# A change to a kernel

A Trainium2 kernel in raw Bass. Each change is traced through the code before it is run; then its result is given, and at the end why.

## The inputs

The reference program's inputs, by name, type and shape:

~~~text
x: float32 [3125, 256]
src: int32 [50000]
dst: int32 [50000]
edge_attr_128: float32 [50000, 128]
edge_type_8: int32 [50000]
edge_weight: float32 [50000]
node_vec1: float32 [3125, 1]
node_vec1_n2: float32 [3125, 1]
L0_gnn_W1: float32 [256, 256]
L0_gnn_al1: float32 [4, 64]
L0_gnn_ar1: float32 [4, 64]
L0_gnn_W2: float32 [256, 256]
L0_gnn_al2: float32 [4, 64]
L0_gnn_ar2: float32 [4, 64]
L1_gnn_z_in: float32 [512, 256]
L1_gnn_z_out: float32 [512, 256]
L1_gnn_W_cent: float32 [1, 256]
L1_gnn_b_cent: float32 [256]
L1_gnn_W_vor: float32 [1, 256]
L1_gnn_b_vor: float32 [256]
L1_gnn_W_sum: float32 [128, 256]
L1_gnn_b_sum: float32 [256]
L2_gnn_weight: float32 [8, 8192]
L3_gnn_c1_w1: float32 [256, 256]
L3_gnn_c1_b1: float32 [256]
L3_gnn_c1_w2: float32 [256, 256]
L3_gnn_c1_b2: float32 [256]
L3_gnn_c1_g: float32 [256]
L3_gnn_c1_b: float32 [256]
L3_gnn_bn1_g: float32 [256]
L3_gnn_bn1_b: float32 [256]
L3_gnn_c2_w1: float32 [256, 256]
L3_gnn_c2_b1: float32 [256]
L3_gnn_c2_w2: float32 [256, 256]
L3_gnn_c2_b2: float32 [256]
L3_gnn_c2_g: float32 [256]
L3_gnn_c2_b: float32 [256]
L3_gnn_bn2_g: float32 [256]
L3_gnn_bn2_b: float32 [256]
~~~

## The kernel

This version passes the check below. Parts that the changes do not touch are left out, as marked.

~~~python
from contextlib import ExitStack
import concourse.bass as bass
from concourse import mybir
ALU = mybir.AluOpType
ACT = mybir.ActivationFunctionType
AX = mybir.AxisListType
F32 = mybir.dt.float32
I32 = mybir.dt.int32
BF16 = mybir.dt.bfloat16
U8 = mybir.dt.uint8
P = 128
N = 3125
E = 50000
D = 256
HEADS = 4
HD = D // HEADS
KD = D // P
AD = 128
RELS = 8
NT = -(-N // P)
NP = NT * P
EC = -(-E // P) + 1
EP = EC * P
HC = EC // 2
PAIRS = EC // 2
T = PAIRS + NT - 1
UB = PAIRS // 2
RING = 28
RELEASE = 3
TURN = 20
NHOT = 4
LAG = 2
PAD_NODE = NP - 1
BIG = 1.0e30
LN_EPS = 1e-5
BN_EPS = 1e-5
W_GAT = D + HEADS + 1
DX = D + 2 * HEADS
AW = 130
ARING = 64
ALOAD = 4
GROUP = 7
GROUPS = HC // GROUP
LOOKS = EC // 4
ARENA = 9860
assert HC == PAIRS and HC + NT - 1 == T and HC % GROUP == 0 and HC % ALOAD == 0 and EC % 4 == 0
assert PAIRS % RING == 0 and T % TURN == 0 and UB <= P and ARING >= NT - 1 + 2 * ALOAD
class Signal:
    def __init__(self, sem):
        self.sem = sem
        self.at = 0
def gnn_program(nc, t, out):
    life = ExitStack()
    def sb(name, shape, dt=F32, scope=None):
        return (scope or life).enter_context(nc.sbuf_tensor(name, shape, dt))
    def psum(name, shape, dt=F32, scope=None):
        return (scope or life).enter_context(nc.psum_tensor(name, shape, dt))
    phase_sems = []
    def sem(name):
        phase_sems.append(nc.alloc_semaphore(name))
        return phase_sems[-1]
    def lasting_sem(name):
        return life.enter_context(nc.semaphore(name))
    def end_phase():
        nc.clear_and_free_semaphores(phase_sems)
        phase_sems.clear()
        nc.all_engine_barrier()
    def dram(name, shape, dt=F32):
        return nc.dram_tensor(name, shape, dt, kind="Internal").ap()
# ... lines 70 to 74 left out
    lo_d = dram("lo_d", [2, EC, P], BF16)
    attr_d = dram("attr_d", [2 * HC * P, AW])
    acc = sb("acc", [P, NT, W_GAT])
    acc_a = sb("acc_a", [P, NT, AW - 1])
    ident = sb("ident", [P, P])
    before = sb("before", [P, P])
# ... lines 81 to 102 left out
    class Steps:
        def __init__(self, tag, scope, gat, attr=None, signals=sem):
# ... lines 105 to 110 left out
            if attr is not None:
# ... lines 112 to 115 left out
                self.attr_landed = [signals(f"{tag}_attr_landed{k}") for k in range(4)]
            self.landed = [r.at for r in pair_landed]
            for r in pair_landed:
                r.at += 32 * (PAIRS // RING)
    def gather_pairs(pool, g, table, index, ring):
        for u in range(PAIRS):
            if u >= RING:
                pool.wait_ge(g.slot_free, u - RING + 1 + RELEASE)
            for j in range(2):
                pool.indirect_dma_start(
                    out=ring[:, u % RING, j, 0:D], out_offset=None, in_=table,
                    in_offset=bass.IndirectOffsetOnAxis(ap=index[:, u, j:j + 1], axis=0),
                ).then_inc(pair_landed[u % RING].sem, 16)
# ... lines 129 to 150 left out
    def load_sorted_attr(sp, g, half, aring):
        rows = attr_d[half * HC * P:(half + 1) * HC * P, :].rearrange("(p c) f -> p c f", p=P)
        n = HC // ALOAD
        for q in range(n + 1):
            if q < n:
                if q >= ARING // ALOAD:
                    sp.wait_ge(g.attr_done, NHOT + ALOAD * (q + 1) - ARING + NT - 1)
                at = ALOAD * q % ARING
                sp.dma_start(aring[:, at:at + ALOAD, :], rows[:, ALOAD * q:ALOAD * (q + 1), :])\
                  .then_inc(g.attr_landed[q % 4], 16)
            if q:
                sp.wait_ge(g.attr_landed[(q - 1) % 4], 16 * ((q - 1) // 4 + 1))
                sp.sem_inc(g.attr_ready, ALOAD)
        sp.sem_inc(g.attr_ready, NT)
# ... lines 165 to 183 left out
        def make_attr_hot(s, k, slot):
            dve.wait_ge(g.attr_done, s + 1)
            dve.wait_ge(g.attr_ready, s + 1)
            dve.tensor_scalar(hot_a[:, k % NHOT, :], lane[:, :],
                              aring[:, slot, AW - 1:AW],
                              minus_tile[:, g.attr, bass.ds(s, 1)], ALU.subtract, ALU.is_equal)\
               .then_inc(g.attr_hot_made, 1)
        def add_step(s, k, tile):
            dve.wait_ge(g.step_done, s + (NHOT + 1))
            dve.wait_ge(g.added, s + NHOT)
            dve.tensor_tensor(acc[:, tile, 0:g.width], acc[:, tile, 0:g.width],
                              ps[k % NHOT][:, 0:g.width], ALU.add).then_inc(g.added, 1)
        def add_attr(s, k, tile):
            dve.wait_ge(g.attr_done, s + (NHOT + 1))
            dve.wait_ge(g.attr_added, s + NHOT)
            dve.tensor_tensor(acc_a[:, tile, :], acc_a[:, tile, :], ps_a[k % NHOT][:, 0:AW - 1],
                              ALU.add).then_inc(g.attr_added, 1)
        def at_tile(q):
            dve.reg_alu(main_tile, regs[q], 31, ALU.bitwise_and)
            return dve.snap(main_tile, min_val=0, max_val=NT - 1)
        def at_attr_tile(q):
            dve.reg_alu(attr_tile, regs[q], 5, ALU.logical_shift_right)
            dve.reg_alu(attr_tile, attr_tile, 31, ALU.bitwise_and)
            return dve.snap(attr_tile, min_val=0, max_val=NT - 1)
        def at_attr_slot(q):
            dve.reg_alu(attr_slot, regs[q], 10, ALU.logical_shift_right)
            return dve.snap(attr_slot, min_val=0, max_val=ARING - 1)
        def turn(i, first=False):
            dve.reg_load(regs, tiles[row:row + 1, bass.ds(TURN * i, TURN)])
            for k in range(TURN):
                s = TURN * i + k
                make_hot(s, k)
                if g.attr is not None:
                    make_attr_hot(s, k, at_attr_slot(k))
                if not first or k >= LAG:
                    add_step(s - LAG, k + TURN - LAG, at_tile(k))
                    if g.attr is not None:
                        add_attr(s - LAG, k + TURN - LAG, at_attr_tile(k))
# ... lines 222 to 270 left out
                def _(pool):
                    gather_pairs(pool, g, table, index, ring)
                @block.scalar
                def _(act):
                    ready_pairs(act, tag, g, ring)
                @block.vector
                def _(dve):
                    dve.memset(acc[:, :, 0:D], 0.0)
                    dve.drain()
                    add_steps(dve, tag, g, hot, ps, acc)
                @block.tensor
                def _(pe):
                    multiply_steps(pe, tag, g, ring, hot, ps)
# ... lines 284 to 308 left out
    QC = EC // 4
    def carve(area, at, shape, dt=F32):
        size = 1
        for n in shape:
            size *= n
        size //= 2 if dt == BF16 else 1
        flat = area[:, at:at + size]
        flat = flat if dt == F32 else flat.bitcast(dt)
        names = " ".join("abcd"[:len(shape)])
        return flat.rearrange(f"p ({names}) -> p {names}", **dict(zip("abcd", shape))) if len(shape) > 1 else flat
# ... lines 319 to 323 left out
    x_early = carve(ring_flat, 0, (NT, D))
    mk = carve(ring_flat, 6400, (NT, HC), BF16)
    running = carve(ring_flat, 8850, (NT, HC))
    loT = carve(ring_flat, 13750, (8, P), BF16)
    src_i = carve(e_flat, 0, (EC,), I32)
    dst_i = carve(e_flat, EC, (3, EC), I32)
    low_i = carve(ex_flat, 0, (2, EC), I32)
    low_f = carve(ex_flat, 2 * EC, (2, EC))
    pos = masks[:, 0:4 * HC].bitcast(F32)
    pos_i = masks[:, 4 * HC:12 * HC].bitcast(I32).rearrange("p (q j) -> p q j", q=2)
    enc_l = masks[0:4, 4096:4096 + 4 * NP].bitcast(F32)
    enc_r = masks[0:4, 4096 + 4 * NP:4096 + 4 * NP + 8 * D].bitcast(F32)
    consts_i = masks[:, 4 * HC:4 * HC + 4 * (T + 1)].bitcast(I32)
    rows_i = carve(acc_flat, 0, (3, 2, 2 * P), I32)
    rows_f = carve(acc_flat, 1536, (4, 2, 2 * P))
# ... lines 339 to 351 left out
    ROWS_AT = 2 * EC * HEADS
# ... lines 353 to 370 left out
    sigb = carve(arena_flat, ARING * AW, (3, 2 * D))
    term_rows = term_d.rearrange("(n p) f -> n p f", p=P)
    pk = wide
    ps = [banks[k] for k in range(NHOT)]
    ps_a = [wide[k // 2][:, k % 2, :] for k in range(NHOT)]
    p_rank = wide[1][:, 1, :]
    p_lo = [wide[0][:, k, :] for k in range(2)]
    p_last = wide[1][:, 0, :]
    p_weight, p_attr = wide[0][:, 0, :], wide[0][:, 1, :]
    attr_v = t["attr"].rearrange("(p j) f -> p j f", p=P)
    feat_rows = feat_d.rearrange("(n p) f -> n p f", p=P)
    mid_rows = mid_d.rearrange("(n p) f -> n p f", p=P)
    weights = [(t["L0_gnn_W1"], t["L0_gnn_al1"], t["L0_gnn_ar1"]),
               (t["L0_gnn_W2"], t["L0_gnn_al2"], t["L0_gnn_ar2"])]
    s_consts, s_ready, s_src, s_srcf, s_ids, s_last_load, s_edge_rows, s_w, s_low = (
        sem(x) for x in ("constants_int", "constants_ready", "src_load", "src_floats", "ids_load", "last_load", "rows_load",
                         "projection_load", "lo_written"))
    s_x = [sem(f"x_load{k}") for k in range(5)]
    s_enc_zero, s_enc_in, s_enc, s_sig, s_term = (
        sem(x) for x in ("enc_zeroed", "enc_load", "encoded", "sigmoids", "terms_added"))
    term_stored = [sem(f"term_stored{k}") for k in range(3)]
    staged = [sem(f"staged{k}") for k in range(2)]
    scattered = [sem(f"scattered{k}") for k in range(2)]
    s_total, s_prefix, s_pos, s_int, s_lot, s_loc = (
        sem(x) for x in ("rank_total", "rank_prefix", "attr_places", "ints", "lo_turned", "lo_copied"))
    s_stats, s_root, s_scale, s_wx, s_row, s_turn, s_turned, s_proj, s_feat = (
        sem(x) for x in ("ln0_stats", "ln0_root", "ln0_scale", "projection_ready", "row_made", "row_turned",
                         "turn_copied", "projected", "feat_copied"))
    stored = [sem(f"feat_stored{k}") for k in range(5)]
    kept = [sem(f"mid_stored{k}") for k in range(3)]
    s_mul, s_neg, s_exp, s_tab, s_ones = (
        sem(x) for x in ("rows_divided", "rows_negated", "rows_raised", "table_ready", "ones_column"))
    s_src_hot, s_dst_hot, s_abs, s_look, s_pick, s_sum = (
        [sem(f"{x}{l}") for l in range(2)]
        for x in ("src_hot", "dst_hot", "dst_apart", "looked_up", "picked", "summed"))
    lo_ready = [[sem(f"lo_ready{l}_{k}") for k in range(4)] for l in range(2)]
    s_e, s_l1, s_l2, s_tr, s_ex, s_exw, s_rows, s_xt = (
        sem(x) for x in ("scores", "edge_columns", "carries", "columns_turned", "raised", "weights_written",
                         "weight_rows", "weights_turned"))
    s_sp, s_cmp, s_tiles, s_expand, s_expanded, s_rel, s_rt, s_acol, s_abound, s_acmp, s_atile = (
        sem(x) for x in ("last_spread", "steps_cmp", "steps_tile", "steps_expand", "steps_expanded", "steps_rel",
                         "steps_turned", "attr_columns", "attr_bounds", "attr_cmp", "attr_tiles"))
    steps = [Steps(f"ga{l}", gat, True, l) for l in range(2)]
    def wait_from(eng, signal, value):
        if value > 0:
            eng.wait_ge(signal, value)
    def stage_attr(sp, g):
        if g >= 2:
            sp.wait_ge(scattered[g % 2], 16 * GROUP * (g // 2))
        sp.dma_start(abuf[:, g % 2, :, 0:AD], attr_v[:, GROUP * g:GROUP * (g + 1), :]).then_inc(staged[g % 2], 16)
        sp.wait_ge(s_srcf, 1)
        sp.dma_start(abuf[:, g % 2, :, AW - 1], src_f[:, GROUP * g:GROUP * (g + 1)],
                     allow_slow_non_contiguous=True).then_inc(staged[g % 2], 16)
    def load_weights(sp, l):
        w, al, ar = weights[l]
        sp.dma_start(wx[:, :, 0:D], w.rearrange("(c p) m -> p c m", p=P)).then_inc(s_w, 16)
        for q, a in enumerate((al, ar)):
            sp.dma_start(aa[:, q, :], a.rearrange("h d -> (h d)").unsqueeze(0).to_broadcast([P, D]))\
              .then_inc(s_w, 16)
    def sp_weights(sp, l, first):
        for g in range(first, GROUPS):
            stage_attr(sp, GROUPS * l + g)
        if l == 0:
            for g in range(2):
                stage_attr(sp, GROUPS + g)
        sp.wait_ge(s_sum[l], LOOKS + 2)
        for k in range(2):
            sp.wait_ge(scattered[k], 16 * GROUP * (GROUPS // 2) * (l + 1))
        load_sorted_attr(sp, steps[l], l, aring)
    def pool_scatter(pool, l):
        pool.wait_ge(s_pos, l + 1)
        for g in range(GROUPS * l, GROUPS * (l + 1)):
            at = GROUP * g
            pool.wait_ge(staged[g % 2], 32 * (g // 2 + 1))
            for k in range(GROUP):
                pool.indirect_dma_start(
                    out=attr_d, in_=abuf[:, g % 2, k, :], in_offset=None,
                    out_offset=bass.IndirectOffsetOnAxis(ap=attr_pos[:, at + k:at + k + 1], axis=0),
                ).then_inc(scattered[g % 2], 16)
    def rank_half(dve, h):
        at = h * HC
        flat, mk_flat = running.rearrange("p n j -> p (n j)"), mk.rearrange("p n j -> p (n j)")
        dve.tensor_tensor(mk, tile_no[:, :].unsqueeze(2).to_broadcast([P, NT, HC]),
                          hi_f[:, 0, at:at + HC].unsqueeze(1).to_broadcast([P, NT, HC]), ALU.is_equal)
        dve.drain()
        dve.tensor_tensor_scan(flat, ones[:, 0:1].to_broadcast([P, NT * HC]), mk_flat, 0.0, ALU.mult, ALU.add)
        dve.drain()
        dve.tensor_copy(total[:, 0:1], running[:, 0, HC - 1:HC])
        dve.tensor_tensor(total[:, 1:NT], running[:, 1:NT, HC - 1], running[:, 0:NT - 1, HC - 1], ALU.subtract)
        dve.drain()
        dve.tensor_tensor(offset[:, :], total[:, :], running[:, :, HC - 1], ALU.subtract).then_inc(s_total, 1)
        dve.wait_ge(s_prefix, h + 1)
        dve.tensor_copy(col_f[0:NT, h:h + 1], p_rank[0:NT, 64:65])
        dve.tensor_tensor_scan(ends[:, :], ones[:, 0:1].to_broadcast([P, NT]), p_rank[:, 32:32 + NT], 0.0,
                               ALU.mult, ALU.add)
        dve.drain()
        dve.tensor_tensor(offset[:, :], offset[:, :], ends[:, :], ALU.add)
        dve.drain()
        dve.tensor_tensor(offset[:, :], offset[:, :], p_rank[:, 32:32 + NT], ALU.subtract)
        dve.drain()
        dve.scalar_tensor_tensor(out=offset[:, :], in0=offset[:, :], scalar=-1.0, in1=p_rank[:, 0:NT],
                                 op0=ALU.add, op1=ALU.add)
        dve.drain()
        for n in range(NT):
            dve.scalar_tensor_tensor(out=running[:, n, :], in0=running[:, n, :], scalar=offset[:, n:n + 1],
                                     in1=mk[:, n, :], op0=ALU.add, op1=ALU.mult)
        dve.drain()
        dve.reduce_sum(pos[:, :], running.rearrange("p n j -> p j n"), AX.X)
        dve.drain()
        dve.tensor_copy(pos_i[:, 0, :], pos[:, :])
        dve.drain()
        dve.tensor_scalar(pos_i[:, 1, :], pos_i[:, 0, :], 7, None, ALU.logical_shift_right)
        dve.drain()
        dve.tensor_scalar(pos_i[:, 0, :], pos_i[:, 0, :], P - 1, None, ALU.bitwise_and)
        dve.tensor_scalar(pos[:, :], pos_i[:, 1, :], float(h * HC * P), None, ALU.add)
        dve.drain()
        dve.scalar_tensor_tensor(out=attr_pos[:, at:at + HC], in0=pos_i[:, 0, :], scalar=float(HC),
                                 in1=pos[:, :], op0=ALU.mult, op1=ALU.add).then_inc(s_pos, 1)
    def rank_prefix(pe, h):
        pe.wait_ge(s_total, h + 1)
        pe.matmul(p_rank[:, 0:NT], before[:, :], total[:, :], start=True, stop=True)
        pe.matmul(p_rank[:, 32:32 + NT], ones[:, :], total[:, :], start=True, stop=True)
        pe.matmul(p_rank[0:NT, 64:65], total[:, :], ones[:, 0:1], start=True, stop=True).then_inc(s_prefix, 1)
    def first_norm(dve):
        for n in range(NT):
            if n % 5 == 0:
                dve.wait_ge(s_x[n // 5], 16)
            dve.bn_stats(stats[:, n, :], x_early[:, n, :])
        dve.drain()
        for n in range(NT):
            dve.bn_aggr(mv[:, n, :], stats[:, n, :])
        dve.drain()
        dve.tensor_scalar(rstd[:, :], mv[:, :, 1], LN_EPS, None, ALU.add).then_inc(s_stats, 1)
        dve.wait_ge(s_root, 1)
        dve.reciprocal(rstd[:, :], rstd[:, :])
        dve.drain()
        dve.scalar_tensor_tensor(out=shift[:, :], in0=mv[:, :, 0], scalar=-1.0, in1=rstd[:, :],
                                 op0=ALU.mult, op1=ALU.mult).then_inc(s_scale, 1)
    def fold_attention(dve, l):
        dve.wait_ge(s_w, 48 * (l + 1))
        for q in range(2):
            dve.tensor_tensor(prod, wx[:, :, 0:D], aa[:, q, :].unsqueeze(1).to_broadcast([P, KD, D]), ALU.mult)
            dve.drain()
            dve.reduce_sum(wx[:, :, D + HEADS * q:D + HEADS * (q + 1)],
                           prod.rearrange("p c (h d) -> p c h d", h=HEADS), AX.X)
            dve.drain()
        dve.sem_inc(s_wx, 1)
    def step_tables(dve):
# ... lines 519 to 532 left out
        dve.drain()
        dve.tensor_scalar(col_f[0:NT, :], col_i[0:NT, :], HC - 1, None, ALU.min)
        dve.drain()
        dve.tensor_scalar(bound[0:NT, 2:4], col_f[0:NT, :], part[0:NT, :], None, ALU.add)
# ... lines 537 to 601 left out
    def spread_tables(pe):
# ... lines 603 to 609 left out
        pe.wait_ge(s_turned, NT)
        pe.wait_ge(s_feat, NT)
        for q in range(2):
            for b in range(2):
                for j in range(2):
                    at = (2 * b + j) * UB
                    last = pe.transpose(banks[q][:, at:at + UB], rows_f[0:UB, q + 1, b, j * P:(j + 1) * P],
                                        ident[0:UB, 0:UB])
        last.then_inc(s_rt, 1)
# ... lines 619 to 636 left out
    def pe_project(pe, l):
        pe.wait_ge(s_wx, l + 1)
        for n in range(NT + 1):
# ... lines 640 to 648 left out
            if n >= 1:
                k = n - 1
                pe.wait_ge(s_turned, NT * l + k + 1)
                wait_from(pe, s_feat, NT * l + k - 1)
                for c in range(KD):
                    last = pe.matmul(banks[2 + k % 2][:, 0:DX], turned[:, k % 2, c * P:(c + 1) * P],
                                     wx[:, c, :], start=(c == 0), stop=(c == KD - 1))
                last.then_inc(s_proj, 1)
    def copy_turned(eng, copy, l, n):
        eng.wait_ge(s_turn, NT * l + n + 1)
        wait_from(eng, s_proj, NT * l + n - 1)
        copy(turned[:, n % 2, :], banks[n % 2][:, 0:D]).then_inc(s_turned, 1)
    def copy_feat(act, l, n):
        act.wait_ge(s_proj, NT * l + n + 1)
        wait_from(act, stored[n % 5], 16 * (5 * l + n // 5))
        act.copy(stage[:, n % 5, :], banks[2 + n % 2][:, 0:D])
        act.copy(el_er[:, :, n], banks[2 + n % 2][:, D:DX]).then_inc(s_feat, 1)
    def store_feat(act, l, n):
        act.wait_ge(s_feat, NT * l + n + 1)
        act.dma_start(feat_rows[n, :, :], stage[:, n % 5, :]).then_inc(stored[n % 5], 16)
    def act_first_project(act):
# ... lines 670 to 719 left out
    def make_masks(dve):
        dve.drain()
        part_of = EC // 14
        for q in range(2):
            for c in range(14):
                r = slice(part_of * c, part_of * (c + 1))
                dve.tensor_tensor(mask[:, r, q * NT:(q + 1) * NT],
                                  tile_no[:, :].unsqueeze(1).to_broadcast([P, part_of, NT]),
                                  hi_f[:, q, r].unsqueeze(2).to_broadcast([P, part_of, NT]), ALU.is_equal)
        dve.drain()
    def act_look(act, l):
        def load(c, k):
            for q in range(2):
                act.dma_start(lo[:, k, q, :], lo_d[q, bass.ds(4 * c, 4), :].rearrange("j p -> (j p)")
                              .unsqueeze(0).to_broadcast([P, 4 * P])).then_inc(lo_ready[l][k], 16)
        def group(c, i, k, more):
            if more:
                act.wait_ge(s_src_hot[l], c + 1)
                act.wait_ge(s_abs[l], c + 1)
                load(c + 3, (k + 3) % 4)
            act.wait_ge(lo_ready[l][k], 32 * i + 32)
            act.activation(apart[:, k % 2, :], lo[:, k, 1, :], ACT.Abs, bias=minus_part[:, 0:1])\
               .then_inc(s_abs[l], 1)
            act.wait_ge(s_abs[l], c + 2)
            act.wait_ge(s_look[l], c + 1)
            act.activation(looked[:, k % 2, 1, :], apart[:, k % 2, :], ACT.Relu, scale=-1.0,
                           bias=ones[:, 0:1]).then_inc(s_dst_hot[l], 1)
# ... lines 747 to 752 left out
        for k in range(3):
            load(k, k)
        turns = LOOKS // 4 - 1
        with act.Fori(0, turns) as i:
            for k in range(4):
                group(4 * i + k, i, k, True)
        for c in range(4 * turns, LOOKS):
            group(c, c // 4, c % 4, c + 3 < LOOKS)
    def dve_look(dve, l):
        flat = el_er[:, :, :].rearrange("p q n -> p (q n)")
        dve.wait_ge(s_feat, NT * (l + 1))
        for k in range(5):
            dve.wait_ge(stored[k], 16 * 5 * (l + 1))
# ... lines 766 to 778 left out
        dve.sem_inc(s_pick[l], 2)
        dve.sem_inc(s_sum[l], 2)
        def one_hot(c, i, k):
            dve.wait_ge(lo_ready[l][k], 32 * i + 32)
            dve.wait_ge(s_look[l], c + 1)
            dve.tensor_scalar(looked[:, k % 2, 0, :], lo[:, k, 0, :], part[:, 0:1], None, ALU.is_equal)\
               .then_inc(s_src_hot[l], 1)
        def pick(c, k):
            dve.wait_ge(s_look[l], c + 3)
            dve.wait_ge(s_sum[l], c + 1)
            dve.tensor_tensor(
                cand[:, k % 2, :, :, :],
                pk[k % 2][:, :, :].rearrange("p b (s x) -> p (b s) x", x=P)[:, :, 0:HEADS * NT]
                .rearrange("p s (h n) -> p s h n", h=HEADS),
                mask[:, bass.ds(4 * c, 4), :].rearrange("p j (q n) -> p (j q) n", q=2).unsqueeze(2)
                .to_broadcast([P, 8, HEADS, NT]), ALU.mult).then_inc(s_pick[l], 1)
        def add_up(c, k):
            dve.wait_ge(s_pick[l], c + 3)
            dve.tensor_reduce(e[:, bass.ds(4 * c, 4), :],
                              cand[:, k % 2, :, :, :].rearrange("p (j q) h n -> p j h q n", q=2),
                              AX.XY, ALU.add).then_inc(s_sum[l], 1)
        one_hot(0, 0, 0)
        one_hot(1, 0, 1)
        with dve.Fori(0, LOOKS // 4) as i:
            for k in range(4):
                pick(4 * i + k, k)
                one_hot(4 * i + k + 2, i + (k + 2) // 4, (k + 2) % 4)
                add_up(4 * i + k, k)
        for c in range(LOOKS // 4 * 4, LOOKS):
            pick(c, c % 4)
            add_up(c, c % 4)
    def pe_look(pe, l):
        def group(c, k):
# ... lines 812 to 814 left out
            for j in range(4):
                for q in range(2):
                    at = (2 * j + q) % 4 * P
                    for piece in range(3):
                        last = pe.matmul(pk[k % 2][:, j // 2, at:at + HEADS * NT],
                                         looked[:, k % 2, q, j * P:(j + 1) * P],
                                         tab[:, piece, q * HEADS * NT:(q + 1) * HEADS * NT],
# ... lines 822 to 826 left out
        pe.sem_inc(s_look[l], 2)
        with pe.Fori(0, LOOKS // 4) as i:
            for k in range(4):
                group(4 * i + k, k)
        for c in range(LOOKS // 4 * 4, LOOKS):
            group(c, c % 4)
    def dve_softmax(dve, l):
        dve.wait_ge(s_sum[l], LOOKS + 2)
        dve.scalar_tensor_tensor(out=e[:, :, :], in0=e[:, :, :], scalar=0.2, in1=e[:, :, :],
                                 op0=ALU.mult, op1=ALU.max)
# ... lines 837 to 872 left out
        dve.memset(acc_flat[:, 0:ROWS_AT], 0.0)
        dve.memset(acc_flat[:, ROWS_AT + 4 * P * HEADS:NT * W_GAT], 0.0)
        for n in range(4):
            b, j = n // 2, n % 2
            dve.wait_ge(s_xt, 4 * l + n + 1)
            dve.tensor_copy(exC[:, b * UB:(b + 1) * UB, j, :],
                            banks[n][:, 0:HEADS * UB].rearrange("p (h u) -> p u h", h=HEADS))
        dve.memset(acc_flat[:, ROWS_AT:ROWS_AT + 4 * P * HEADS], 0.0)
        dve.drain()
        dve.sem_inc(s_exc, 1)
    def pe_softmax(pe, l):
        for way in range(2):
            pe.wait_ge(s_l1, 2 * l + way + 1)
            pe.transpose(banks[0][0:HEADS, 0:P], edge_col[:, 0:HEADS], ident[:, :])
            pe.transpose(banks[0][0:HEADS, P:2 * P], edge_col[:, HEADS:2 * HEADS], ident[:, :])\
              .then_inc(s_tr, 1)
            pe.wait_ge(s_l2, 2 * l + way + 1)
            pe.transpose(banks[1][:, 0:HEADS], carry[:, 2, :], ident[0:HEADS, 0:HEADS]).then_inc(s_tr, 1)
        pe.wait_ge(s_rows, 16 * (l + 1))
        for n in range(4):
            b, j = n // 2, n % 2
            for h in range(HEADS):
                last = pe.transpose(banks[n][:, h * UB:(h + 1) * UB],
                                    rows[0:UB, b, :].rearrange("u (j q h) -> u j h q", j=2, h=HEADS)[:, j, h, :],
                                    ident[0:UB, 0:UB])
            last.then_inc(s_xt, 1)
    def act_softmax(act, l):
        act.wait_ge(s_e, l + 1)
        act.activation(e[:, :, :], e[:, :, :], ACT.Exp).then_inc(s_ex, 1)
        act.wait_ge(s_ex, l + 1)
        act.dma_start(weight_d.rearrange("e (q h) -> (e q) h", h=HEADS).rearrange("(p j) h -> p (j h)", p=P),
                      e[:, :, :].rearrange("p j h -> p (j h)")).then_inc(s_exw, 16)
        act.wait_ge(s_exw, 16 * (l + 1))
        act.dma_start(rows[0:UB, :, :], weight_d.rearrange("(b u) f -> u b f", b=2)).then_inc(s_rows, 16)
    s_made, s_exc = sem("tables_made"), sem("weights_in_place")
    with nc.Block() as block:
        @block.sync
        def _(sp):
            sp.dma_start(src_i, t["src"].rearrange("(p j) -> p j", p=P)).then_inc(s_src, 16)
            for g in range(2):
                stage_attr(sp, g)
            for q in range(3):
                sp.dma_start(dst_i[:, q, :], t["dst_ext"][q:q + EP].rearrange("(p j) -> p j", p=P))\
                  .then_inc(s_ids, 16)
            for k in range(5):
                sp.dma_start(x_early[:, 5 * k:5 * k + 5, :],
                             t["x"].rearrange("(n p) f -> p n f", p=P)[:, 5 * k:5 * k + 5, :])\
                  .then_inc(s_x[k], 16)
            sp.wait_ge(s_enc_zero, 1)
            for q, name in enumerate(("cent", "ones", "vor", "ones")):
                sp.dma_start(enc_l[q:q + 1, :], t[name].unsqueeze(0)).then_inc(s_enc_in, 16)
            for q, (w, b) in enumerate((("L1_gnn_W_cent", "L1_gnn_b_cent"), ("L1_gnn_W_vor", "L1_gnn_b_vor"))):
                sp.dma_start(enc_r[2 * q:2 * q + 1, q * D:(q + 1) * D], t[w]).then_inc(s_enc_in, 16)
                sp.dma_start(enc_r[2 * q + 1:2 * q + 2, q * D:(q + 1) * D], t[b].unsqueeze(0)).then_inc(s_enc_in, 16)
            load_weights(sp, 0)
            sp.dma_start(last_i[0:1, :], t["dst"].rearrange("(u p) -> u p", p=2 * P)[:, 2 * P - 1].unsqueeze(0),
                         allow_slow_non_contiguous=True).then_inc(s_last_load, 16)
            for q, name in enumerate(("dst", "src", "type")):
                sp.dma_start(rows_i[0:UB, q, :, :], t[name].rearrange("(b u e) -> u b e", b=2, e=2 * P))\
                  .then_inc(s_edge_rows, 16)
            sp.dma_start(rows_f[0:UB, 3, :, :], t["weight"].rearrange("(b u e) -> u b e", b=2, e=2 * P))\
              .then_inc(s_edge_rows, 16)
            for n in range(NT):
                sp.wait_ge(s_term, n + 1)
                sp.dma_start(term_rows[n, :, :], sigb[:, n % 3, 0:D]).then_inc(term_stored[n % 3], 16)
            for q in range(2):
                for c in range(4):
                    sp.wait_ge(s_loc, 4 * q + c + 1)
                    sp.dma_start(lo_d[q, c * QC:(c + 1) * QC, :], loT[0:QC, 4 * q + c, :]).then_inc(s_low, 16)
            sp_weights(sp, 0, 2)
            for g in range(2, 4):
                stage_attr(sp, GROUPS + g)
            sp.wait_ge(steps[0].step_done, T + NHOT)
            sp.wait_ge(steps[0].attr_done, T + NHOT)
            load_weights(sp, 1)
            sp_weights(sp, 1, 4)
            for k in range(3):
                sp.wait_ge(kept[k], 16 * (9 if k == 0 else 8))
        @block.gpsimd
        def _(pool):
            pool.iota(consts_i[:, 0:T], pattern=[[1, T]], base=0, channel_multiplier=0)
            pool.iota(consts_i[:, T:T + 1], pattern=[[0, 1]], base=0, channel_multiplier=1).then_inc(s_consts, 1)
            pool.memset(enc_r, 0.0).then_inc(s_enc_zero, 1)
            pool.memset(ones[:, :], 1.0)
            pool.memset(ident[:, :], 0.0)
            pool.memset(before[:, :], 1.0)
            pool.memset(upto[:, :], 1.0)
            pool.drain()
            pool.affine_select(out=ident[:, :], in_=ident[:, :], compare_op=ALU.not_equal, fill=1.0,
                               base=0, pattern=[[-1, P]], channel_multiplier=1)
            pool.affine_select(out=before[:, :], in_=before[:, :], compare_op=ALU.is_gt, fill=0.0,
                               base=0, pattern=[[1, P]], channel_multiplier=-1)
            pool.affine_select(out=upto[:, :], in_=upto[:, :], compare_op=ALU.is_ge, fill=0.0,
                               base=0, pattern=[[1, P]], channel_multiplier=-1).then_inc(s_ready, 1)
            pool.memset(abuf[:, :, :, AD:AD + 1], 1.0)
            pool.memset(acc_a[:, :, :], 0.0).then_inc(s_ready, 1)
            for n in range(NT):
                pool.wait_ge(s_sig, n + 1)
                pool.tensor_tensor(sigb[:, n % 3, 0:D], sigb[:, n % 3, 0:D], sigb[:, n % 3, D:2 * D], ALU.add)\
                    .then_inc(s_term, 1)
            pool.wait_ge(s_ready, 2)
            pool_scatter(pool, 0)
            for k in range(5):
                pool.wait_ge(stored[k], 16 * 5)
            pool.wait_ge(s_made, 1)
            pool.memset(ring[:, :, :, W_GAT - 1:W_GAT], 1.0).then_inc(s_ones, 1)
            gather_pairs(pool, steps[0], feat_d, srcC, ring)
            pool_scatter(pool, 1)
            for k in range(5):
                pool.wait_ge(stored[k], 16 * 10)
            gather_pairs(pool, steps[1], feat_d, srcC, ring)
        @block.scalar
        def _(act):
            for n in range(NT):
                act.wait_ge(s_enc, n + 1)
                wait_from(act, term_stored[n % 3], 16 * (n // 3))
                act.activation(sigb[:, n % 3, :], banks[n % 2][:, :], ACT.Sigmoid).then_inc(s_sig, 1)
            act_first_project(act)
            act_look(act, 0)
            act_softmax(act, 0)
            act.wait_ge(s_exc, 1)
            act.wait_ge(s_ones, 1)
            ready_pairs(act, "ga0", steps[0], ring)
            act_second_project(act)
            act_look(act, 1)
            act_softmax(act, 1)
            act.wait_ge(s_exc, 2)
            ready_pairs(act, "ga1", steps[1], ring)
        @block.vector
        def _(dve):
            dve.wait_ge(s_consts, 1)
            dve.tensor_copy(step_no[:, :], consts_i[:, 0:T])
            dve.tensor_copy(lane[:, :], consts_i[:, 0:P])
            dve.tensor_copy(part[:, :], consts_i[:, T:T + 1])
            dve.tensor_copy(tile_no[:, :], consts_i[:, 0:NT])
            dve.wait_ge(s_src, 16)
            dve.tensor_scalar(low_i[:, 0, :], src_i, 7, None, ALU.logical_shift_right)
            dve.tensor_copy(src_f[:, :], src_i).then_inc(s_srcf, 1)
            dve.drain()
            dve.tensor_scalar(minus_part[:, :], part[:, :], -1.0, None, ALU.mult)
            dve.tensor_copy(hi_f[:, 0, :], low_i[:, 0, :])
            dve.drain()
            dve.wait_ge(s_ready, 2)
            rank_half(dve, 0)
            dve.wait_ge(s_ids, 48)
            for q, ids in enumerate((src_i, dst_i[:, 1, :])):
# ... lines 1019 to 1078 left out
    X = sb("X", [P, NT, D])
    HB = sb("HB", [P, NT, D])
    def middle():
# ... lines 1082 to 1086 left out
        s_att, s_neg, s_exp, s_norm, s_ln, s_root, s_shift, s_h, s_used, s_h2 = (
            sem(x) for x in ("mid_att", "mid_neg", "mid_exp", "mid_moments", "mid_logs", "mid_roots", "mid_shifts",
                             "mid_first", "mid_terms_used", "mid_second"))
        s_at, s_atc, s_sum, s_u, s_ht, s_htc, s_rel, s_rc = (
            sem(x) for x in ("mid_attr_turned", "mid_attr_copied", "mid_attr_projected", "mid_sum_taken",
                             "mid_turned", "mid_turn_copied", "mid_related", "mid_rel_copied"))
        s_rst = [sem(f"mid_rel_stored{k}") for k in range(4)]
        GROUPS_OF = [(0, 1), (1, 5), (5, 10), (10, 15), (15, 20), (20, 25)]
        SUB = D // 8
        NST = 4
        with ExitStack() as scope:
# ... lines 1098 to 1110 left out
            move = sb("mid_shift", [P, 3, 2], scope=scope)
            at = sb("mid_at", [P, 2, P], scope=scope)
            ht = sb("mid_ht", [P, 2, D], scope=scope)
            blocks = sb("mid_blocks", [P, KD, RELS, P], scope=scope)
# ... lines 1115 to 1122 left out
            def load_group(sp, c):
                r = slice(*GROUPS_OF[c])
                sp.dma_start(HB[:, r, :], h1_rows[:, r, :]).then_inc(s_in[c], 16)
                sp.dma_start(X[:, r, :], x_rows[:, r, :]).then_inc(s_in[c], 16)
            def load_terms(sp, n):
                if n >= 6:
                    sp.wait_ge(s_used, n - 5)
                sp.dma_start(term[:, n % 6, :], term_rows[n, :, :]).then_inc(s_term[n % 6], 16)
            with nc.Block() as block:
# ... lines 1132 to 1177 left out
                def _(pe):
                    pe.wait_ge(s_w, 32)
                    for i in range(NT + 9):
# ... lines 1181 to 1186 left out
                        if 0 <= n < NT:
                            pe.wait_ge(s_atc, n + 1)
                            pe.matmul(p_attr[n % 2][:, P:P + D], at[:, n % 2, :], wsum[:, :],
                                      start=True, stop=True).then_inc(s_sum, 1)
                        n = i - 6
                        if 0 <= n < NT:
# ... lines 1193 to 1212 left out
                def _(act):
                    def copy_related(n, q):
                        c, g = q // 2, q % 2
                        act.wait_ge(s_rel, 4 * n + q + 1)
                        act.copy(stage[:, n % NST, 4 * g:4 * g + 4, c * P:(c + 1) * P],
                                 p_rel[q][:, :].rearrange("p (r o) -> p r o", r=4)).then_inc(s_rc, 1)
                    act.preload_act_table_set("natural_log_exp_and_others")
                    for i in range(NT + 9):
# ... lines 1221 to 1238 left out
                        if i < NT:
                            act.wait_ge(s_at, i + 1)
                            if i >= 2:
                                act.wait_ge(s_sum, i - 1)
                            act.copy(at[:, i % 2, :], p_attr[i % 2][:, 0:P]).then_inc(s_atc, 1)
                        n = i - 8
                        if 0 <= n < NT:
# ... lines 1246 to 1266 left out
                def _(dve):
# ... lines 1268 to 1278 left out
                    for i in range(NT + 9):
# ... lines 1280 to 1308 left out
                        if 0 <= n < NT:
                            dve.wait_ge(s_sum, n + 1)
                            dve.scalar_tensor_tensor(out=u[:, n % 2, :], in0=bsum[:, :],
                                                     scalar=acc_a[:, n, AD:AD + 1],
# ... lines 1313 to 1345 left out
    def tail():
        convs = ("c1", "c2")
        CH = [(4 * r, min(4 * r + 4, NT)) for r in range(-(-NT // 4))]
        NR = len(CH)
        WIDTHS = [min(N, b * P) - a * P for a, b in CH]
# ... lines 1351 to 1353 left out
        AT = ring_flat[:, 0:KD * NP].rearrange("p (c n) -> p c n", c=KD)
        G = ring_flat[:, KD * NP:2 * KD * NP].rearrange("p (c n) -> p c n", c=KD)
# ... lines 1356 to 1378 left out
        s_at, s_ata, s_atd, s_p, s_g, s_coef, s_sqrt, s_n1, s_n2 = (
            [sem(f"t_{tag}_{x}") for tag in convs]
            for x in ("turned", "even_copied", "odd_copied", "convolved", "evicted", "coefs", "sqrt", "normed",
                      "normed_again"))
        s_back, s_sum, s_out = sem("t_back"), sem("t_out_sum"), sem("t_out_ready")
        s_fin = [sem(f"t_out_stored{k}") for k in range(5)]
        def wait_from(eng, signal, value):
            if value > 0:
                eng.wait_ge(signal, value)
        def sp_store_feat(sp, z):
            for n in range(NT):
                sp.wait_ge(s_relu, NT * z + n + 1)
                sp.dma_start(feat_rows[n, :, :], stage[:, n % 5, :]).then_inc(stored[n % 5], 16)
        def act_rectify(act, z, n):
            act.wait_ge(s_bias, NT * z + n + 1)
            act.activation(stage[:, n % 5, :], stage[:, n % 5, :], ACT.Relu).then_inc(s_relu, 1)
        def dve_bias(dve, z, n):
            dve.wait_ge(s_proj, NT * z + n + 1)
            wait_from(dve, stored[n % 5], 16 * (5 * z + n // 5))
            dve.tensor_tensor(stage[:, n % 5, :], pf[n % 2][:, 0:D], b1[:, z, :], ALU.add).then_inc(s_bias, 1)
        def pe_project(pe, z, n, source):
            wait_from(pe, s_bias, NT * z + n - 1)
            for c in range(KD):
                last = pe.matmul(pf[n % 2][:, 0:D], source(c), W1[:, z, c, :], start=(c == 0), stop=(c == KD - 1))
            last.then_inc(s_proj, 1)
# ... lines 1404 to 1436 left out
        def pe_normalise(pe):
            for n in range(NT + 1):
                if n < NT:
                    pe.wait_ge(s_norm, n + 1)
                    wait_from(pe, s_htc, n - 1)
                    for c in range(KD):
                        last = pe.transpose(pt[n % 2][:, c * P:(c + 1) * P], HB[:, n, c * P:(c + 1) * P], ident[:, :])
                    last.then_inc(s_ht, 1)
                if n >= 1:
                    pe.wait_ge(s_htc, n)
                    pe_project(pe, 0, n - 1, lambda c: ht[:, (n - 1) % 2, c * P:(c + 1) * P])
        def pe_convolve(pe, z):
            def chunk(r):
                a0, a1 = CH[r]
                pe.wait_ge(s_ata[z], -(-a1 // 2))
                pe.wait_ge(s_atd[z], a1 // 2)
                for c in range(KD):
                    if r:
                        pe.wait_ge(s_g[z], KD * (r - 1) + c + 1)
                    for a in range(KD):
                        last = pe.matmul(pf[c][:, 0:(a1 - a0) * P], W2[:, z, a, c * P:(c + 1) * P],
                                         AT[:, a, a0 * P:a1 * P], start=(a == 0), stop=(a == KD - 1))
                    last.then_inc(s_p[z], 1)
# ... lines 1460 to 1471 left out
        def copy_turned(eng, copy, z, n):
            eng.wait_ge(s_at[z], n + 1)
            copy(AT[:, :, n * P:(n + 1) * P], pt[n % 2][:, 0:D].rearrange("p (c m) -> p c m", c=KD))\
                .then_inc((s_ata, s_atd)[n % 2][z], 1)
        def act_convolve(act, z):
            def evict(r):
                a0, a1 = CH[r]
                for c in range(KD):
                    act.wait_ge(s_p[z], KD * r + c + 1)
                    act.activation(G[:, c, a0 * P:a1 * P], pf[c][:, 0:(a1 - a0) * P], ACT.Identity,
                                   bias=b2[:, z, c:c + 1]).then_inc(s_g[z], 1)
# ... lines 1483 to 1489 left out
        def act_norm(act, z, q, r, signal, func):
            a0, a1 = CH[r]
            for c in range(KD):
                act.activation(G[:, c, a0 * P:a1 * P], G[:, c, a0 * P:a1 * P], func, bias=bsc[:, c, 1:2],
                               scale=bsc[:, c, 0:1]).then_inc(signal, 1)
        def act_sqrt(act, z, q):
            act.wait_ge(s_coef[z], 2 * q + 1)
            act.activation(bsc[:, :, 0], bmv[:, :, 1], ACT.Sqrt, bias=eps[:, 1:2]).then_inc(s_sqrt[z], 1)
            act.wait_ge(s_coef[z], 2 * q + 2)
        def dve_stats(dve, signal, r):
            for c in range(KD):
                dve.wait_ge(signal, KD * r + c + 1)
                dve.bn_stats(bn[:, c, r, :], G[:, c, CH[r][0] * P:CH[r][0] * P + WIDTHS[r]])
# ... lines 1503 to 1515 left out
        def dve_convolve(dve, z):
            for r, (a0, a1) in enumerate(CH):
                for n in range(a0, a1):
                    if n % 2:
                        copy_turned(dve, dve.tensor_copy, z, n)
                if r:
                    dve_stats(dve, s_g[z], r - 1)
            dve_stats(dve, s_g[z], NR - 1)
            dve_coefs(dve, z, 0)
            for r in range(NR):
                dve_stats(dve, s_n1[z], r)
            dve_coefs(dve, z, 1)
        with nc.Block() as block:
# ... lines 1529 to 1552 left out
            def _(pool):
                gather_pairs(pool, g_rel, rel_d, relC, ring)
                for z in range(2):
                    if z:
                        pool.wait_ge(s_at[0], NT)
                        pool.memset(acc[:, :, 0:D], 0.0).then_inc(s_zero, 1)
                    for k in range(5):
                        pool.wait_ge(stored[k], 16 * 5 * (z + 1))
                    gather_pairs(pool, g_conv[z], feat_d, srcC, ring)
# ... lines 1562 to 1582 left out
            def _(dve):
# ... lines 1584 to 1597 left out
                for n in range(NT + 1):
                    if n < NT:
                        dve.wait_ge(s_back, n + 1)
                        wait_from(dve, s_out, n - 2)
                        dve.tensor_tensor(tmp[:, n % 3, :], pt[n % 2][:, 0:D], HB[:, n, :], ALU.add).then_inc(s_sum, 1)
                    if n >= 1:
                        k = n - 1
                        dve.wait_ge(s_sum, k + 1)
                        dve.scalar_tensor_tensor(out=X[:, k, :], in0=tmp[:, k % 3, :], scalar=0.0, in1=X[:, k, :],
                                                 op0=ALU.max, op1=ALU.add).then_inc(s_out, 1)
            @block.tensor
            def _(pe):
# ... lines 1610 to 1620 left out
                for r, (a0, a1) in enumerate(CH):
                    pe.wait_ge(s_n2[1], KD * (r + 1))
                    for n in range(a0, a1):
                        wait_from(pe, s_sum, n - 1)
                        for c in range(KD):
                            last = pe.transpose(pt[n % 2][:, c * P:(c + 1) * P], G[:, c, n * P:(n + 1) * P],
# ... lines 1627 to 1630 left out
def kernel(**inputs):
# ... lines 1632 to 1635 left out
    def padded(v, rows, fill=0):
        out = np.full((rows,) + v.shape[1:], fill, v.dtype)
        out[:v.shape[0]] = v
        return out
# ... lines 1640 to 1656 left out
    t = {k: nc.dram_tensor(f"in_{k}", v.shape, mybir.dt.from_np(v.dtype), kind="ExternalInput").ap()
         for k, v in arrays.items()}
    out = nc.dram_tensor("out_0", (N, D), F32, kind="ExternalOutput").ap()
# ... lines 1660 to 1663 left out
~~~

## The check

Each version is built for the chip and then run in the instruction-level simulator with its race detector on. The run must end, and the outputs must be finite and agree with the reference within bounds. A version can fail by a data race, a semaphore race, a deadlock, NaN or inf, wrong values, a read of memory that it has not written, or a refusal by the build. The simulator fills memory that was never written with NaN and refuses most reads of bytes that still belong to an earlier tile.

## Change 1, to the kernel above

~~~diff
--- before.py
+++ after.py
@@ -438,11 +438,19 @@
             sp.wait_ge(scattered[k], 16 * GROUP * (GROUPS // 2) * (l + 1))
         load_sorted_attr(sp, steps[l], l, aring)
     def pool_scatter(pool, l):
+        free, by_tile = ((28, 25), (0, 50))[l]
+        looks_from = (75, 50)[l]
+        def pace(i):
+            if free <= i < free + by_tile:
+                pool.wait_ge(s_feat, NT * l + (i - free) * NT // by_tile + 1)
+            elif looks_from <= i < looks_from + LOOKS:
+                pool.wait_ge(s_sum[l], i - looks_from + 2)
         pool.wait_ge(s_pos, l + 1)
         for g in range(GROUPS * l, GROUPS * (l + 1)):
             at = GROUP * g
             pool.wait_ge(staged[g % 2], 32 * (g // 2 + 1))
             for k in range(GROUP):
+                pace(at + k - HC * l)
                 pool.indirect_dma_start(
                     out=attr_d, in_=abuf[:, g % 2, k, :], in_offset=None,
                     out_offset=bass.IndirectOffsetOnAxis(ap=attr_pos[:, at + k:at + k + 1], axis=0),
~~~

### Trace

1. The diff has one hunk, in `pool_scatter`. It adds `free, by_tile`, `looks_from` and `pace(i)`, and calls `pace(at + k - HC * l)` before each indirect scatter. It touches the Pool queue only, with new waits on `s_feat` and `s_sum[l]`. No buffer, bank, shape or increment changes.

2. Constants: EC = 391 + 1 = 392, HC = PAIRS = 196, NT = 25, LOOKS = 98, GROUPS = 28, GROUP = 7, T = 220. For l = 0, g runs 0..27 and i runs 0..195. For l = 1, g runs 28..55, `at` starts at 196, and subtracting HC gives 0..195 again. The index is sound.

3. Thresholds, l = 0: i = 28 waits `s_feat` >= 1, i = 40 waits 13, i = 52 waits 25. i = 75 waits `s_sum[0]` >= 2, i = 124 waits 51, i = 172 waits 99. `dve.sem_inc(s_sum[l], 2)` plus 98 `add_up` increments give 100, so every value is reachable in number.

4. Thresholds, l = 1: i = 0 waits 25 + 0 + 1 = 26, i = 25 waits 25 + 12 + 1 = 38, i = 49 waits 25 + 24 + 1 = 50. i = 50..147 wait `s_sum[1]` >= 2..99. Two layers of `copy_feat` give 50. Also within range.

5. Could different increments meet these waits? The printed `s_feat` increment is the `act.copy` in `copy_feat`, and those of `s_sum` are on the vector queue. The Trainium skill's PSUM page calls the ScalarE and VectorE queues strict FIFO, so each count names one prefix of the work. Extra waits on Pool also remove no ordering that other engines had.

6. Does layer 0 wait in a ring? SP issues `load_weights(sp, 0)`, the x loads and the `lo_d` writes before `sp_weights(sp, 0, 2)`. Projection and look-up of layer 0 therefore need nothing from SP that follows a `scattered` wait. Pool's `s_sig` additions precede `pool_scatter(pool, 0)`. SP stalls at `stage_attr` while Pool is paced, but the printed producers of `s_feat` 1..25 and `s_sum[0]` do not await it. The bodies of `act_first_project` and part of the looks are left out; nothing printed closes a ring here.

7. End of layer 0: `sp_weights(sp, 0, 2)` stages groups 28 and 29, each waiting `scattered[g % 2]` >= 112 * 14 = 1568, which the 14 groups per parity of layer 0 supply. Then it waits for `s_sum[0]` >= 100 and loads the sorted rows. Pool goes on to `gather_pairs(pool, steps[0], ...)`, none of which has new waits. This passes.

8. Layer 1 start: after the gathers Pool enters `pool_scatter(pool, 1)`. `s_pos` >= 2 and `staged[0]` >= 32 * 15 can be met, since group 28 was staged. Next, `pace(0)` is `0 <= 0 < 50`, so Pool blocks on `s_feat` >= 26 before any scatter of group 28.

9. What does `s_feat` = 26 need? `act.wait_ge(s_proj, NT * l + n + 1)` in `copy_feat` asks 26. That increment is in `pe_project(pe, 1)`, which begins `pe.wait_ge(s_wx, l + 1)`, that is 2. The printed `s_wx` increment ends `fold_attention`, which for l = 1 begins `dve.wait_ge(s_w, 48 * (l + 1))`, that is 96.

10. Who brings `s_w` from 48 to 96? `load_weights(sp, 1)`, with three DMAs of 16. Its place in the SP block, whose body is printed whole, follows `for g in range(2, 4): stage_attr(sp, GROUPS + g)` and the `step_done` and `attr_done` waits.

11. `stage_attr(sp, 30)` issues `sp.wait_ge(scattered[30 % 2], 16 * GROUP * (30 // 2))`: `scattered[0]` >= 112 * 15 = 1680. Layer 0 leaves 1568. The missing 112 are exactly the seven scatters of group 28, which Pool has not issued because of step 8.

12. Ring: Pool at `s_feat` >= 26, needing act, then PE, then `s_wx` 2, then `s_w` 96, then SP past `scattered[0]` >= 1680, then Pool's group 28. Could a schedule avoid it? Each wait precedes its dependent work in program order on its own queue, so none can. Before the change Pool issued group 28 needing only `s_pos` and `staged`, and SP moved on.

13. Remaining place, l = 1 `s_sum[1]` waits: never reached. Left-out bodies (`act_second_project`, `dve_second_project`) cannot supply `s_w`, since `load_weights` takes the SP queue and is called in its printed order.

14. Weighing: indices, counts and the semaphore discipline hold, and layer 0 should run. The ring in layer 1 is certain on every schedule and nothing earlier fails, so the forecast is that the run stops with Pool, SP, DVE, PE and act waiting on each other.

Verdict before the run: it deadlocks (chance of passing: 3 in 100).

### Result

The version deadlocked.

~~~text
DeadlockException: Deadlock detected!
simulate(): machine quiescent with 6 timeline(s) still parked — deadlock:
  Core 0: PL waits for ACT, ACT waits for DVE, DVE waits for SP, SP waits for PL.
  The program has branches, so an instruction said to be still to come may never run.
  Core 0: PL is stuck at I-2905 (RegisterMove, just before kernel.py:454): feat_copied (Sem168) is 25 and must be >= 26. ACT I-7326 (TensorCopy, kernel.py:673) would add 1, but comes 18 instructions after I-7297, where ACT is stuck; 24 more instructions would add to it.
  Core 0: ACT is stuck at I-7297 (EventSemaphore, just before kernel.py:697): rows_divided (Sem177) is 0 and must be >= 1. DVE I-12061 (TensorTensor, kernel.py:717) would add 1, but comes 13 instructions after I-12047, where DVE is stuck; 24 more instructions would add to it.
  Core 0: DVE is stuck at I-12047 (TensorTensor, kernel.py:520): projection_load (Sem135) is 48 and must be >= 96. SP I-456 (DMACopy, kernel.py:426) would add 16, but comes 5 instructions after I-447, where SP is stuck; 2 more instructions would add to it.
  Core 0: SP is stuck at I-447 (DMACopy, kernel.py:420): scattered0 (Sem152) is 1568 and must be >= 1680. PL I-2906 (DMACopy, kernel.py:454) would add 16, but comes 1 instruction after I-2905, where PL is stuck; 97 more instructions would add to it.
  Core 0: PE is stuck at I-15698 (EventSemaphore, just before kernel.py:652): projection_ready (Sem163) is 1 and must be >= 2. DVE I-12054 (Drain, just before kernel.py:709) would add 1, but comes 7 instructions after I-12047, where DVE is stuck.
~~~

## Trying a fix

Step 12's ring: PL holds at feat_copied 25 of 26, ACT at rows_divided, DVE at projection_load 48 of 96, SP at scattered0 1568 of 1680. Layer 1's first 14 scatters must run unpaced, since groups 30 and 31 are staged before load_weights(sp, 1).

~~~diff
--- before.py
+++ after.py
@@ -439,5 +439,5 @@
         load_sorted_attr(sp, steps[l], l, aring)
     def pool_scatter(pool, l):
-        free, by_tile = ((28, 25), (0, 50))[l]
+        free, by_tile = ((28, 25), (14, 36))[l]
         looks_from = (75, 50)[l]
         def pace(i):
~~~

Groups 28 and 29 now meet only s_pos and staged, so SP passes 1680 on both parities and reaches load_weights(sp, 1). From i = 14 to 49 the thresholds run from 26 to 50, all reachable; the s_sum[1] window still starts at 50. The main risk is a left-out layer 1 body that needs something later from Pool or SP. The printed queues show none, and layer 0 already ran with both kinds of pacing. Chance of passing: 93 in 100.

The patched version passed the check.

The run confirms that the ring is gone and that layer 1 completes with `(14, 36)`; the patched version was not run on a chip. The patch cures the fault and adds no order. It gives up pacing for layer 1's first 14 scatters and packs the `s_feat` waits into the next 36. "must run unpaced" is too strong: issuing `load_weights(sp, 1)`, with the `step_done` and `attr_done` waits in front of it, before groups 30 and 31 are staged would also break this ring. Parts of layer 1 are left out.

## Why change 1 failed

The deciding rule comes from the code and the message: each queue meets its waits in program order, so a wait that only later work of the paced queue can satisfy closes a cycle when the count that the paced queue awaits needs another queue to get past that wait first. The same early staging stood in the first kernel; there Pool issued group 28 without waiting for `s_feat`, and that protected these lines. A chip would hang too (not run); the Trainium skill's page on debugging hangs lists unsatisfiable semaphore waits as a cause.

The trace in hindsight. The forecast was right. Step 11 decided it, with steps 8 to 10 and the ring in step 12. One link is less complete than the report: steps 9 and 12 run from act through `s_proj` and PE. That dependency holds, but ACT stops earlier, on `rows_divided`, in a body that is left out, and waits directly for DVE; PE is parked on `projection_ready` beside the reported ring. Step 6 left layer 0 partly open because of left-out bodies; the result settles it, since the run reached layer 1. Step 4's range for `s_sum[1]` is borne out by the patched version, which keeps those waits.

To carry over. When waits are added to pace one queue, follow each awaited count back to its producer's inputs, and check whether another queue must first get past a wait, such as one for the reuse of a buffer, that only the paced queue's later work can meet.
